# Fused pre-norm channel attention and top-1 expert FFN in raw Bass: looped two-stage pipeline, on-chip token ranking, indirect row scatter and block-wise expert pass

A Trainium2 kernel in raw Bass, reviewed for correctness before it was run.

## The reference

~~~python
import numpy as np
import jax
import jax.numpy as jnp
def _softmax(x, axis=-1):
    return jax.nn.softmax(x, axis=axis)
def _gelu(x):
    return jax.nn.gelu(x, approximate=True)
def _silu(x):
    return jax.nn.silu(x)
def _sigmoid(x):
    return jax.nn.sigmoid(x)
def _layernorm(x, axis=-1, eps=1e-05):
    m = jnp.mean(x, axis=axis, keepdims=True)
    v = jnp.var(x, axis=axis, keepdims=True)
    return (x - m) / jnp.sqrt(v + eps)
def _scatter_add(tgt, idx, src, axis=0):
    return tgt.at[idx].add(src)
def _segment_sum(src, seg, n):
    return jax.ops.segment_sum(src, seg, n)
kernel_name = 'mk_seq_preln_d1_jaxref_r8_9f2772'
def setup_inputs(seed: int=0):
    np.random.seed(seed)
    _w = jnp.asarray
    def _L0_attn_setup():
        import jax, jax.numpy as jnp
        import numpy as np
        NUM_HEADS = 1
        LN_EPS = 1e-05
        key = jax.random.key(seed)
        ks = jax.random.split(key, 4)
        B, L, D = (8, 512, 128)
        x = jax.random.normal(ks[0], (B, L, D), dtype=jnp.float32)
        qkv_w = jax.random.normal(ks[1], (3 * D, D), dtype=jnp.float32) * np.float32(np.sqrt(1.0 / D))
        qkv_b = jnp.zeros((3 * D,), dtype=jnp.float32)
        proj_w = jax.random.normal(ks[2], (D, D), dtype=jnp.float32) * np.float32(np.sqrt(1.0 / D))
        proj_b = jnp.zeros((D,), dtype=jnp.float32)
        return {'x': x, 'norm_w': jnp.ones((D,), dtype=jnp.float32), 'norm_b': jnp.zeros((D,), dtype=jnp.float32), 'qkv_w': qkv_w, 'qkv_b': qkv_b, 'proj_w': proj_w, 'proj_b': proj_b}
    _L0_attn_in = _L0_attn_setup()
    def _L0_ffn_setup():
        import jax, jax.numpy as jnp
        import numpy as np
        E, D, F = (8, 128, 512)
        B, S = (4, 256)
        def _layernorm(x, g, b, eps=1e-05):
            mu = jnp.mean(x, axis=-1, keepdims=True)
            var = jnp.var(x, axis=-1, keepdims=True)
            return (x - mu) * jax.lax.rsqrt(var + eps) * g + b
        key = jax.random.key(seed)
        ks = jax.random.split(key, 5)
        return {'input_features': jax.random.normal(ks[0], (B, S, D), jnp.float32), 'centroids': jax.random.normal(ks[1], (E, D), jnp.float32) * 0.1, 'ln_g': jnp.ones((E, D), jnp.float32), 'ln_b': jnp.zeros((E, D), jnp.float32), 'w1': jax.random.normal(ks[2], (E, F, D), jnp.float32) * (1.0 / np.sqrt(D).astype(np.float32)), 'b1': jnp.zeros((E, F), jnp.float32), 'w2': jax.random.normal(ks[3], (E, D, F), jnp.float32) * (1.0 / np.sqrt(F).astype(np.float32)), 'b2': jnp.zeros((E, D), jnp.float32)}
    _L0_ffn_in = _L0_ffn_setup()
    _d = {'L0_attn_x': _L0_attn_in['x'], 'L0_attn_norm_w': _L0_attn_in['norm_w'], 'L0_attn_norm_b': _L0_attn_in['norm_b'], 'L0_attn_qkv_w': _L0_attn_in['qkv_w'], 'L0_attn_qkv_b': _L0_attn_in['qkv_b'], 'L0_attn_proj_w': _L0_attn_in['proj_w'], 'L0_attn_proj_b': _L0_attn_in['proj_b'], 'L0_ffn_centroids': _L0_ffn_in['centroids'], 'L0_ffn_ln_g': _L0_ffn_in['ln_g'], 'L0_ffn_ln_b': _L0_ffn_in['ln_b'], 'L0_ffn_w1': _L0_ffn_in['w1'], 'L0_ffn_b1': _L0_ffn_in['b1'], 'L0_ffn_w2': _L0_ffn_in['w2'], 'L0_ffn_b2': _L0_ffn_in['b2']}
    _x0 = _d['L0_attn_x']
    _d['L0_attn_x'] = jax.random.normal(jax.random.fold_in(jax.random.key(seed), 1), (16, 256, 128), dtype=_x0.dtype)
    del _x0
    return _d
def reference(L0_attn_x, L0_attn_norm_w, L0_attn_norm_b, L0_attn_qkv_w, L0_attn_qkv_b, L0_attn_proj_w, L0_attn_proj_b, L0_ffn_centroids, L0_ffn_ln_g, L0_ffn_ln_b, L0_ffn_w1, L0_ffn_b1, L0_ffn_w2, L0_ffn_b2):
    def _L0_attn_ref(x, norm_w, norm_b, qkv_w, qkv_b, proj_w, proj_b):
        import jax, jax.numpy as jnp
        import numpy as np
        NUM_HEADS = 1
        LN_EPS = 1e-05
        B, L, D = x.shape
        H = NUM_HEADS
        mu = jnp.mean(x, axis=-1, keepdims=True)
        var = jnp.mean(jnp.square(x - mu), axis=-1, keepdims=True)
        h = (x - mu) / jnp.sqrt(var + LN_EPS) * norm_w + norm_b
        qkv = h @ qkv_w.T + qkv_b
        qkv = qkv.reshape(B * H, L // H, 3, D)
        q, k, v = (qkv[..., 0, :], qkv[..., 1, :], qkv[..., 2, :])
        scale = np.float32(1.0 / np.sqrt(L // H))
        w = jax.nn.softmax(jnp.einsum('ncq,nck->nqk', q, k * scale), axis=2)
        a = jnp.einsum('nqk,nck->ncq', w, v)
        a = a.reshape(B, L, D)
        return a @ proj_w.T + proj_b + x
    def _L0_ffn_ref(input_features, centroids, ln_g, ln_b, w1, b1, w2, b2):
        import jax, jax.numpy as jnp
        import numpy as np
        E, D, F = (8, 128, 512)
        B, S = (4, 256)
        def _layernorm(x, g, b, eps=1e-05):
            mu = jnp.mean(x, axis=-1, keepdims=True)
            var = jnp.var(x, axis=-1, keepdims=True)
            return (x - mu) * jax.lax.rsqrt(var + eps) * g + b
        Bf, Sf, Df = input_features.shape
        x = input_features.reshape(-1, Df)
        aff = x @ centroids.T
        assign = jnp.argmax(aff, axis=1)
        order = jnp.argsort(assign)
        xs = x[order]
        es = assign[order]
        alpha = jax.nn.sigmoid(jnp.take_along_axis(aff[order], es[:, None], axis=1))
        nE = centroids.shape[0]
        y = jnp.zeros_like(xs)
        for e in range(nE):
            h = _layernorm(xs, ln_g[e], ln_b[e])
            h = jax.nn.relu(h @ w1[e].T + b1[e])
            ye = xs + h @ w2[e].T + b2[e]
            y = y + jnp.where((es == e)[:, None], ye, 0.0)
        out_sorted = alpha * y + (1.0 - alpha) * xs
        inv = jnp.argsort(order)
        return out_sorted[inv].reshape(Bf, Sf, Df)
    x = L0_attn_x
    x = x + _L0_attn_ref(_layernorm(x, axis=-1), L0_attn_norm_w, L0_attn_norm_b, L0_attn_qkv_w, L0_attn_qkv_b, L0_attn_proj_w, L0_attn_proj_b)
    x = x + _L0_ffn_ref(_layernorm(x, axis=-1), L0_ffn_centroids, L0_ffn_ln_g, L0_ffn_ln_b, L0_ffn_w1, L0_ffn_b1, L0_ffn_w2, L0_ffn_b2)
    return x
_drawn_inputs = setup_inputs
def setup_inputs(seed=0):
    import zlib
    import numpy as np
    out = dict(_drawn_inputs(seed))
    spreads = {'L0_attn_norm_w': (1.0, 0.2),
     'L0_attn_norm_b': (0.0, 0.1),
     'L0_attn_qkv_b': (0.0, 0.1),
     'L0_attn_proj_b': (0.0, 0.1),
     'L0_ffn_ln_g': (1.0, 0.2),
     'L0_ffn_ln_b': (0.0, 0.41),
     'L0_ffn_b1': (0.0, 0.422),
     'L0_ffn_b2': (0.0, 0.305)}
    factors = {}
    for name, (base, spread) in spreads.items():
        noise = np.random.default_rng([zlib.crc32(name.encode()), seed]).standard_normal(out[name].shape)
        drawn = base * np.exp(spread * noise) if base else spread * noise
        out[name] = jnp.asarray(drawn.astype(out[name].dtype))
    for name, factor in factors.items():
        out[name] = (out[name] * factor).astype(out[name].dtype)
    return out
~~~

## The kernel

A first version; none has passed the check yet.

The kernel computes the whole layer in one launch. Both layer norms, the qkv bias and the projection bias are folded into weights by shifting each normalised row by one, so attention reduces to a Gram matrix per batch and a chain of 128-wide products. Each token is assigned to an expert, ranked with triangular matmuls and scattered with its scalars into a DRAM buffer grouped by expert. The FFN then runs over at most 39 blocks of 128 rows, each with one expert's weights, and scatters results back to token order. Five engines run software-pipelined loops ordered by hand-placed semaphores.

~~~python
from contextlib import ExitStack
import numpy as np
import concourse.bass as bass
from concourse import mybir
P = 128
D = 128
B, L = 16, 256
TOKENS = B * L
E, F = 8, 512
FC = F // P
TILES = TOKENS // P
ST = 4
STEPS = TILES // ST
AW = D + E
OW = AW + E
EPS = 1e-5
SCALE = 1.0 / 16.0
NBLK = TILES + E - 1
CAP = TOKENS + P
ROWS = E * CAP + P
C_HA, C_HB, C_SA, C_SB, C_AL, C_TOK = D, D + 1, D + 2, D + 3, D + 4, D + 5
RW = D + 6
NO_TOKEN = 1 << 20
ALU = mybir.AluOpType
ACT = mybir.ActivationFunctionType
AX = mybir.AxisListType
F32 = mybir.dt.float32
BF16 = mybir.dt.bfloat16
I32 = mybir.dt.int32
U32 = mybir.dt.uint32
A_W, A_P, A_C, A_G, A_B, A_COL = 0, 384, 512, 520, 528, 536
A_END = 539
K_DESC, K_ECAP = 0, ST * E
K_END = 2 * ST * E
T_BLK = 0
T_THR = T_BLK + NBLK * E
T_LOW = T_THR + E * TILES
T_B128 = T_LOW + E * E
T_ECAP = T_B128 + NBLK
T_END = T_ECAP + E
class Step:
    def __init__(self, i, c):
        self.i, self.c = i, c
        self.num = 2 * i + c
        self.par = c % 2
        self.turn = i + c // 2
    def is_first(self):
        return isinstance(self.i, int) and self.num == 0
    def since(self, k):
        return self.c >= k if not isinstance(self.i, int) else self.num >= k
    def plus(self, k):
        return Step(self.i, self.c + k)
class Chain:
    def __init__(self, eng, sem):
        self.eng, self.sem, self.count, self.turns = eng, sem, 0, None
    def link(self, ins):
        self.count += 1
        ins.then_inc(self.sem, 1)
        self.eng.wait_ge(self.sem, self.count if self.turns is None else self.turns * self.per + self.count)
    def loop(self, i, per):
        self.turns, self.per, self.before = i, per, self.count
    def end(self, turns):
        assert self.count - self.before == self.per, self.count - self.before
        self.turns, self.count = None, self.before + turns * self.per
def build(nc, x, attn_w, proj_w, qkv_b, w1, w2, b1, b2, const_f, const_b, ident, token_ids, table_c, filler, out):
    with ExitStack() as ctx:
        def sb(name, shape, dt=F32):
            return ctx.enter_context(nc.sbuf_tensor(name, shape, dt))
        def sem(name):
            return ctx.enter_context(nc.semaphore(name))
        scratch = nc.dram_tensor("rows_by_expert", [ROWS, RW], F32, kind="Internal").ap()
        bank = [ctx.enter_context(nc.psum_tensor(f"bank{k}", [P, 512], F32)) for k in range(6)]
        bank_o = ctx.enter_context(nc.psum_tensor("bank_o", [P, 2, 512], F32))
        ps_t, ps_c, ps_u, ps_s, ps_m, ps_g = bank
        ps_rank = ps_g[:, 288:288 + ST * E]
        ps_xt = [bank[0], bank[1]]
        ps_ha = [bank[2], bank[3]]
        ps_hb = [bank[4], bank[5]]
        ps_y = [bank_o[:, 0, :], bank_o[:, 1, :]]
        x_sb = sb("x_sb", [P, TILES * D])
        aw = sb("aw", [P, A_END])
        pw = sb("pw", [P, D])
        qb = sb("qb", [1, 3 * D])
        w1_sb = sb("w1_sb", [P, E * F])
        w2_sb = sb("w2_sb", [P, E * FC * D])
        b1_sb = sb("b1_sb", [P, E * FC])
        b2_sb = sb("b2_sb", [P, E * D])
        cf = sb("cf", [P, K_END])
        cb = sb("cb", [P, 2 * P], BF16)
        tokid = sb("tokid", [P, TILES], I32)
        tc = sb("tc", [1, T_END])
        fill_sb = sb("fill_sb", [P, RW])
        tri, ones_b = cb[:, 0:P], cb[:, P:2 * P]
        one_d = sb("one_d", [P, P])
        mhalf = sb("mhalf", [P, TILES])
        kcon = sb("kcon", [P, 7, TILES])
        mone = sb("mone", [P, ST])
        nbw = sb("nbw", [P, 1])
        nb_t = sb("nb_t", [P, P])
        pb_t = sb("pb_t", [P, P])
        wt = sb("wt", [P, 3 * D])
        wv = sb("wv", [P, D])
        ic = sb("ic", [P, AW])
        pt = sb("pt", [P, AW])
        pbias = sb("pbias", [P, AW])
        wq_t, wk_t = wt[:, 0:D], wt[:, D:2 * D]
        idt = ic[:, 0:D]
        bn1 = sb("bn1", [P, TILES, 6])
        bn2 = [sb(f"bn2_{k}", [P, ST, 6]) for k in range(2)]
        mom = sb("mom", [P, 6, TILES])
        r1 = sb("r1", [P, TILES])
        rho = sb("rho", [P, TILES])
        hbias = sb("hbias", [P, TILES])
        xs1 = sb("xs1", [P, TILES])
        mr1 = sb("mr1", [P, TILES])
        rfac = sb("rfac", [P, TILES])
        mom2 = sb("mom2", [P, 8, ST])
        rs2 = sb("rs2", [P, 2, ST])
        sc2 = sb("sc2", [P, 3, ST])
        xh = [sb(f"xh_{k}", [P, ST, D]) for k in range(2)]
        xt = [sb(f"xt_{k}", [P, ST * D]) for k in range(2)]
        c_sb = sb("c_sb", [P, 2 * D])
        u_sb = sb("u_sb", [P, 2 * D])
        w_sb = sb("w_sb", [P, 2, D])
        wn_sb = sb("wn_sb", [P, 2, D])
        m_sb = sb("m_sb", [P, 2 * AW])
        g_sb = sb("g_sb", [P, 2, OW])
        smax = sb("smax", [P, 2])
        nmax = sb("nmax", [P, 2])
        den = sb("den", [P, 2])
        rden = sb("rden", [P, 2])
        rows = [sb(f"rows_{k}", [P, ST, RW]) for k in range(2)]
        aff0 = sb("aff0", [P, ST, E])
        aff = sb("aff", [P, ST, E])
        amax = [sb(f"amax_{k}", [P, ST]) for k in range(2)]
        hit = sb("hit", [P, ST, E])
        val = sb("val", [P, ST, E])
        first = sb("first", [P, ST])
        onehot = [sb(f"onehot_{k}", [P, ST, E], BF16) for k in range(2)]
        osum = sb("osum", [P, E])
        acc = [sb(f"acc_{k}", [P, E], BF16) for k in range(2)]
        pos = sb("pos", [P, ST, E])
        posh = sb("posh", [P, ST, E])
        posf = sb("posf", [P, ST])
        slot = [sb(f"slot_{k}", [P, ST], U32) for k in range(2)]
        nlog = [sb(f"nlog_{k}", [P, ST]) for k in range(2)]
        eneg = [sb(f"eneg_{k}", [P, ST]) for k in range(2)]
        epos = sb("epos", [P, ST])
        cnt = sb("cnt", [1, E])
        over = sb("over", [1, E, TILES])
        nblk = sb("nblk", [1, E])
        low = sb("low", [1, E, E])
        cum = sb("cum", [1, E])
        past = sb("past", [1, NBLK, E])
        pastn = sb("pastn", [1, NBLK, E])
        bex = sb("bex", [1, NBLK])
        bcum = sb("bcum", [1, NBLK])
        bst = sb("bst", [1, NBLK])
        bst2 = sb("bst2", [1, NBLK])
        frow_f = sb("frow_f", [1, E])
        fill_row = sb("fill_row", [1, E], I32)
        blk_row = sb("blk_row", [1, NBLK], I32)
        blk_exp = sb("blk_exp", [1, NBLK], I32)
        rin = sb("rin", [P, NBLK * RW])
        hn = [sb(f"hn_{k}", [P, D]) for k in range(2)]
        ht = [sb(f"ht_{k}", [P, P]) for k in range(2)]
        w1_now = [sb(f"w1_now_{k}", [P, F]) for k in range(2)]
        hid = [sb(f"hid_{k}", [P, FC, P]) for k in range(2)]
        base = [sb(f"base_{k}", [P, D]) for k in range(2)]
        base2 = [sb(f"base2_{k}", [P, D]) for k in range(2)]
        ob = [sb(f"ob_{k}", [P, D]) for k in range(2)]
        tix = [sb(f"tix_{k}", [P, 1], U32) for k in range(2)]
        x_in = [sem(f"x_in_{k}") for k in range(2)]
        aw_in, const_in, w1_in, w2_in, small_in = (sem(n) for n in ("aw_in", "const_in", "w1_in", "w2_in", "small_in"))
        set_ready, prep_in, prep_mm, prep_ready = (sem(n) for n in ("set_ready", "prep_in", "prep_mm", "prep_ready"))
        dve_own, pool_own, pool_set = sem("dve_own"), sem("pool_own"), sem("pool_set")
        settled = sem("settled")
        stats1, h_scalars, x1_scalars, xh_ready = sem("stats1"), sem("h_scalars"), sem("x1_scalars"), sem("xh_ready")
        c_done, t_done, u_done, s_done, m_done, g_done, o_done = (sem(n) for n in (
            "c_done", "t_done", "u_done", "s_done", "m_done", "g_done", "o_done"))
        c_ready, xt_ready, u_ready, m_ready, g_ready = (sem(n) for n in (
            "c_ready", "xt_ready", "u_ready", "m_ready", "g_ready"))
        nmax_ready, exp_done, wn_ready = sem("nmax_ready"), sem("exp_done"), sem("wn_ready")
        x1_ready, o_read, stats2, onehot_ready = sem("x1_ready"), sem("o_read"), sem("stats2"), sem("onehot_ready")
        amax_ready = sem("amax_ready")
        acc_ready, rank_done, slot_ready = sem("acc_ready"), sem("rank_done"), sem("slot_ready")
        nlog_ready, eneg_ready = sem("nlog_ready"), sem("eneg_ready")
        row_scalars = sem("row_scalars")
        stored = [sem(f"stored_{k}") for k in range(2)]
        total_done, fill_ready, table_ready, fill_done = (sem(n) for n in (
            "total_done", "fill_ready", "table_ready", "fill_done"))
        row_in = [sem(f"row_in_{k}") for k in range(2)]
        hn_ready, xt2_done, ht_ready, l1_done, relu_a, relu_b = (sem(n) for n in (
            "hn_ready", "xt2_done", "ht_ready", "l1_done", "relu_a", "relu_b"))
        base_ready, base_used, l2_done, ob_ready, tix_ready = (sem(n) for n in (
            "base_ready", "base_used", "l2_done", "ob_ready", "tix_ready"))
        w1_ready = sem("w1_ready")
        out_done = [sem(f"out_done_{k}") for k in range(2)]
        block = ctx.enter_context(nc.Block())
        def x_tile(st, t):
            return x_sb[:, bass.ds(st.num * (ST * D) + t * D, D)]
        LOOP = (STEPS - 2) // 2
        def slots(eng, body, chain=None, per=0):
            body(Step(0, 0))
            body(Step(0, 1))
            with eng.Fori(0, LOOP) as i:
                if chain:
                    chain.loop(i, per)
                body(Step(i, 2))
                body(Step(i, 3))
            if chain:
                chain.end(LOOP)
            for c in range(2 + 2 * LOOP, STEPS + 2):
                body(Step(0, c))
        def within(st, first, last):
            lo, hi = (st.num, st.num) if isinstance(st.i, int) else (st.c, st.c + 2 * (LOOP - 1))
            assert (first <= lo and hi <= last) or hi < first or lo > last, (first, last, lo, hi)
            return first <= lo and hi <= last
        BLOOP = (NBLK - 3) // 2
        def blocks(eng, body):
            body(Step(0, 0))
            with eng.Fori(0, BLOOP) as i:
                body(Step(i, 1))
                body(Step(i, 2))
            for c in range(1 + 2 * BLOOP, NBLK + 1):
                body(Step(0, c))
        def has(st, last):
            return not isinstance(st.i, int) or st.num <= last
        def settle(eng):
            eng.sem_inc(settled, 1)
        def expert(eng, st):
            return eng.value_load(blk_exp[0:1, bass.ds(st.num, 1)], min_val=0, max_val=E - 1)
        @block.sync
        def _(sp):
            sp.dma_start(aw[:], attn_w).then_inc(aw_in, 16)
            with sp.Fori(0, STEPS // 2) as i:
                for k in range(2):
                    sp.wait_ge(x_in[k], 16 * i)
                    src = x[:, bass.ds((2 * i + k) * 2, 2)]
                    dst = x_sb[:, bass.ds((2 * i + k) * (ST * D), ST * D)].rearrange("p (n a) -> p n a", n=2)
                    sp.dma_start(dst, src).then_inc(x_in[k], 16)
            sp.wait_ge(const_in, 16 * 6)
            sp.dma_start(scratch[E * CAP:E * CAP + P, :], fill_sb[:]).then_inc(fill_done, 16)
            sp.wait_ge(fill_ready, 1)
            with sp.Fori(0, E) as e:
                r = sp.value_load(fill_row[0:1, bass.ds(e, 1)], min_val=0, max_val=ROWS - P)
                sp.dma_start(scratch[bass.ds(r, P), :], fill_sb[:]).then_inc(fill_done, 16)
            sp.wait_ge(fill_done, 16 * (E + 1))
            for k in range(2):
                sp.wait_ge(stored[k], 16 * ST * STEPS // 2)
            sp.wait_ge(table_ready, 1)
            def load(st):
                if not has(st, NBLK - 1):
                    return
                sp.wait_ge(row_in[st.par], 16 * st.turn)
                r = sp.value_load(blk_row[0:1, bass.ds(st.num, 1)], min_val=0, max_val=ROWS - P)
                sp.dma_start(rin[:, bass.ds(st.num * RW, RW)], scratch[bass.ds(r, P), :]).then_inc(row_in[st.par], 16)
            blocks(sp, load)
            sp.wait_ge(out_done[0], 16 * ((NBLK + 1) // 2))
            sp.wait_ge(out_done[1], 16 * (NBLK // 2))
        @block.gpsimd
        def _(pool):
            own = Chain(pool, pool_own)
            pool.memset(mhalf[:], -0.5)
            for n, v in enumerate([0.5, 1.0 / D, 0.25, EPS, 0.0, -1.0, 1.0]):
                pool.memset(kcon[:, n, :], v)
            pool.memset(mone[:], -1.0).then_inc(pool_set, 1)
            pool.wait_ge(pool_set, 1)
            def kc(n, width):
                return kcon[:, n, 0:width]
            def moments(bn, m, width):
                pool.tensor_tensor(m[:, 2, :], bn[:, :, 1], bn[:, :, 4], ALU.add)
                pool.tensor_tensor(m[:, 3, :], bn[:, :, 2], bn[:, :, 5], ALU.add)
                own.link(pool.tensor_tensor(m[:, 4, :], bn[:, :, 1], bn[:, :, 4], ALU.subtract))
                pool.tensor_tensor(m[:, 0, :], m[:, 2, :], kc(0, width), ALU.mult)
                pool.tensor_tensor(m[:, 3, :], m[:, 3, :], kc(1, width), ALU.mult)
                own.link(pool.tensor_tensor(m[:, 5, :], m[:, 4, :], kc(2, width), ALU.mult))
                own.link(pool.tensor_tensor(m[:, 4, :], m[:, 4, :], m[:, 5, :], ALU.mult))
                own.link(pool.tensor_tensor(m[:, 1, :], m[:, 3, :], m[:, 4, :], ALU.add))
            def scalars1():
                pool.wait_ge(stats1, STEPS)
                moments(bn1[:], mom, TILES)
                mean, var = mom[:, 0, :], mom[:, 1, :]
                pool.tensor_scalar(mom[:, 2, :], var, EPS, None, ALU.add)
                own.link(pool.tensor_scalar(mom[:, 3, :], var, 1.0 + EPS, EPS * EPS, ALU.mult, ALU.add))
                own.link(pool.tensor_tensor(rho[:], mom[:, 3, :], mhalf[:], ALU.pow))
                own.link(pool.tensor_tensor(mom[:, 4, :], mean, rho[:], ALU.mult))
                pool.tensor_scalar(hbias[:], mom[:, 4, :], -1.0, 1.0, ALU.mult, ALU.add).then_inc(h_scalars, 1)
                own.link(pool.tensor_tensor(r1[:], mom[:, 2, :], mhalf[:], ALU.pow))
                pool.tensor_tensor(mr1[:], mean, r1[:], ALU.mult)
                pool.tensor_scalar(xs1[:], r1[:], 1.0, None, ALU.add)
                own.link(pool.tensor_tensor(mom[:, 5, :], mom[:, 3, :], rho[:], ALU.mult))
                own.link(pool.tensor_tensor(rfac[:], mom[:, 5, :], xs1[:], ALU.mult))
                pool.drain().then_inc(x1_scalars, 1)
            def scalars2(st):
                pool.wait_ge(stats2, st.num + 1)
                r, k = rows[st.par], st.par
                moments(bn2[k][:], mom2, ST)
                mean, var = mom2[:, 0, :], mom2[:, 1, :]
                own.link(pool.tensor_tensor(mom2[:, 6, :], var, kc(3, ST), ALU.add))
                own.link(pool.tensor_tensor(mom2[:, 5, :], mom2[:, 6, :], kc(3, ST), ALU.mult))
                own.link(pool.tensor_tensor(mom2[:, 7, :], mom2[:, 5, :], var, ALU.add))
                own.link(pool.tensor_tensor(rs2[:], mom2[:, 6:8, :], mhalf[:, 0:2 * ST].rearrange("p (a t) -> p a t", a=2), ALU.pow))
                pool.wait_ge(amax_ready, st.num + 1)
                pool.tensor_tensor(sc2[:, 0, :], rs2[:, 0, :], amax[k][:], ALU.mult)
                pool.tensor_tensor(sc2[:, 1, :], mean, rs2[:, 1, :], ALU.mult)
                own.link(pool.tensor_tensor(sc2[:, 2, :], mean, rs2[:, 0, :], ALU.mult))
                pool.tensor_tensor(nlog[k][:], sc2[:, 0, :], kc(5, ST), ALU.mult).then_inc(nlog_ready, 1)
                own.link(pool.tensor_tensor(sc2[:, 2, :], sc2[:, 2, :], mr1[:, bass.ds(st.num * ST, ST)], ALU.add))
                pool.tensor_tensor(r[:, :, C_SB], sc2[:, 2, :], kc(5, ST), ALU.mult)
                pool.tensor_copy(r[:, :, C_HA], rs2[:, 1, :])
                pool.tensor_scalar(r[:, :, C_HB], sc2[:, 1, :], -1.0, None, ALU.mult)
                pool.tensor_scalar(r[:, :, C_SA], rs2[:, 0, :], 1.0, None, ALU.add).then_inc(row_scalars, 1)
            def store_rows(st):
                k = st.par
                pool.wait_ge(eneg_ready, st.num + 1)
                own.link(pool.tensor_tensor(epos[:], eneg[k][:], kc(6, ST), ALU.add))
                own.link(pool.tensor_tensor(rows[k][:, :, C_AL], epos[:], mone[:], ALU.pow))
                pool.wait_ge(slot_ready, st.num + 1)
                pool.wait_ge(row_scalars, st.num + 1)
                settle(pool)
                for t in range(ST):
                    pool.indirect_dma_start(scratch, bass.IndirectOffsetOnAxis(ap=slot[k][:, t:t + 1], axis=0),
                                            rows[k][:, t, :], None).then_inc(stored[k], 16)
            scalars1()
            def body(st):
                if within(st, 2, STEPS + 1):
                    store_rows(st.plus(-2))
                if within(st, 1, STEPS):
                    scalars2(st.plus(-1))
            slots(pool, body, own, 24)
            def give(st):
                if not st.is_first():
                    b = st.plus(-1)
                    pool.wait_ge(out_done[b.par], 16 * b.turn)
                    settle(pool)
                    pool.tensor_copy(tix[b.par][:], rin[:, bass.ds(b.num * RW + C_TOK, 1)].bitcast(U32)).then_inc(tix_ready, 1)
                    pool.wait_ge(tix_ready, b.num + 1)
                    pool.wait_ge(ob_ready, b.num + 1)
                    settle(pool)
                    pool.indirect_dma_start(out, bass.IndirectOffsetOnAxis(ap=tix[b.par][:], axis=0), ob[b.par][:], None,
                                            bounds_check=TOKENS - 1, oob_is_err=False).then_inc(out_done[b.par], 16)
            pool.wait_ge(row_in[0], 16)
            blocks(pool, give)
        @block.scalar
        def _(act):
            act.dma_start(cf[:], const_f).then_inc(const_in, 16)
            act.dma_start(ic[:, 0:D], ident).then_inc(const_in, 16)
            act.dma_start(cb[:], const_b).then_inc(const_in, 16)
            act.dma_start(tokid[:], token_ids).then_inc(const_in, 16)
            act.dma_start(tc[:], table_c).then_inc(const_in, 16)
            act.dma_start(fill_sb[:], filler).then_inc(const_in, 16)
            act.dma_start(pw[:], proj_w).then_inc(small_in, 16)
            act.dma_start(qb[:], qkv_b).then_inc(small_in, 16)
            act.dma_start(b1_sb[:], b1).then_inc(w1_in, 16)
            act.dma_start(w1_sb[:], w1).then_inc(w1_in, 16)
            act.dma_start(b2_sb[:], b2.partition_broadcast(P)).then_inc(w2_in, 16)
            act.dma_start(w2_sb[:], w2).then_inc(w2_in, 16)
            def normalise(st):
                if st.is_first():
                    act.wait_ge(h_scalars, 1)
                if st.since(1):
                    act.wait_ge(t_done, st.num - 1)
                for t in range(ST):
                    col = st.num * ST + t
                    last = act.activation(xh[st.par][:, t, :], x_tile(st, t), ACT.Identity,
                                          bias=hbias[:, bass.ds(col, 1)], scale=rho[:, bass.ds(col, 1)])
                last.then_inc(xh_ready, 1)
            def body(st):
                if within(st, 2, STEPS + 1):
                    q = st.plus(-2)
                    act.wait_ge(nlog_ready, q.num + 1)
                    act.activation(eneg[q.par][:], nlog[q.par][:], ACT.Exp).then_inc(eneg_ready, 1)
                if within(st, 0, STEPS - 1):
                    normalise(st)
                    act.wait_ge(c_done, st.num + 1)
                    act.wait_ge(u_done, st.num)
                    act.copy(c_sb[:], ps_c[:, 0:2 * D]).then_inc(c_ready, 1)
                if within(st, 1, STEPS):
                    act.wait_ge(m_done, st.num)
                    act.wait_ge(g_done, st.num - 1)
                    act.copy(m_sb[:], ps_m[:, 0:2 * AW]).then_inc(m_ready, 1)
                if within(st, 0, STEPS - 1):
                    act.wait_ge(t_done, st.num + 1)
                    if st.since(1):
                        act.wait_ge(o_done, st.num - 1)
                    act.copy(xt[st.par][:], ps_t[:]).then_inc(xt_ready, 1)
                    act.wait_ge(nmax_ready, st.num + 1)
                    act.wait_ge(wn_ready, st.num)
                    for b in range(2):
                        last = act.activation(w_sb[:, b, :], ps_s[:, b * D:(b + 1) * D], ACT.Exp, bias=nmax[:, b:b + 1],
                                              scale=SCALE, accum_out=den[:, b:b + 1])
                    last.then_inc(exp_done, 1)
            slots(act, body)
            def turn(st):
                act.wait_ge(xt2_done, st.num + 1)
                if st.since(1):
                    act.wait_ge(l1_done, st.num - 1)
                settle(act)
                e = expert(act, st)
                act.activation(ht[st.par][:], ps_xt[st.par][:, 0:P], ACT.Identity, bias=aw[:, bass.ds(e + A_B, 1)],
                               scale=aw[:, bass.ds(e + A_G, 1)]).then_inc(ht_ready, 1)
            def block_body(st):
                if st.is_first():
                    turn(st)
                if has(st.plus(1), NBLK - 1):
                    turn(st.plus(1))
                if has(st, NBLK - 1):
                    row = st.num * RW
                    if st.since(1):
                        act.wait_ge(base_used, st.num - 1)
                    act.activation(base[st.par][:], rin[:, bass.ds(row, D)], ACT.Identity, bias=rin[:, bass.ds(row + C_SB, 1)],
                                   scale=rin[:, bass.ds(row + C_SA, 1)]).then_inc(base_ready, 1)
                    act.wait_ge(l1_done, st.num + 1)
                    if st.since(1):
                        act.wait_ge(l2_done, st.num - 1)
                    settle(act)
                    e = expert(act, st)
                    for c in range(2):
                        last = act.activation(hid[st.par][:, c, :], ps_ha[st.par][:, c * P:(c + 1) * P], ACT.Relu,
                                              bias=b1_sb[:, bass.ds(e * FC + c, 1)])
                    last.then_inc(relu_a, 1)
            act.wait_ge(table_ready, 1)
            act.wait_ge(row_in[0], 16)
            act.wait_ge(w1_in, 32)
            blocks(act, block_body)
        @block.vector
        def _(dve):
            own = Chain(dve, dve_own)
            dve.memset(one_d[:], 1.0 / D)
            dve.memset(acc[0][:], 0.0)
            dve.wait_ge(aw_in, 16)
            own.link(dve.tensor_tensor(nbw[:], aw[:, A_COL + 1:A_COL + 2], aw[:, A_COL:A_COL + 1], ALU.subtract))
            dve.tensor_scalar(nb_t[:], one_d[:], nbw[:], None, ALU.mult)
            dve.tensor_scalar(pb_t[:], one_d[:], aw[:, A_COL + 2:A_COL + 3], None, ALU.mult).then_inc(prep_in, 1)
            dve.wait_ge(prep_mm, 1)
            dve.scalar_tensor_tensor(out=wt[:], in0=aw[:, 0:3 * D], scalar=aw[:, A_COL:A_COL + 1], in1=bank[0][:, 0:3 * D],
                                     op0=ALU.mult, op1=ALU.add).then_inc(prep_in, 1)
            dve.wait_ge(prep_mm, 2)
            dve.tensor_tensor(ic[:, D:AW], aw[:, A_C:A_C + E], bank[1][:, 0:E], ALU.subtract).then_inc(prep_in, 1)
            dve.tensor_copy(pt[:, 0:D], aw[:, A_P:A_P + D])
            dve.wait_ge(prep_in, 3)
            for b in range(2):
                dve.tensor_copy(g_sb[:, b, AW:OW], ic[:, D:AW])
            dve.wait_ge(prep_mm, 3)
            dve.tensor_copy(wv[:], bank[2][:, 0:D])
            dve.wait_ge(prep_mm, 4)
            dve.tensor_copy(pbias[:], bank[3][:, 0:AW])
            dve.tensor_copy(pt[:, D:AW], bank[4][:, 0:E]).then_inc(prep_ready, 1)
            dve.wait_ge(prep_ready, 1)
            dve.wait_ge(const_in, 16 * 6)
            with dve.Fori(0, STEPS // 2) as i:
                for k in range(2):
                    st = Step(i, k)
                    dve.wait_ge(x_in[k], 16 * (i + 1))
                    for t in range(ST):
                        last = dve.bn_stats(bn1[:, bass.ds(st.num * ST + t, 1), :].rearrange("p a s -> p (a s)"), x_tile(st, t))
                    last.then_inc(stats1, 1)
            def softmax_max(st):
                dve.wait_ge(s_done, st.num + 1)
                own.link(dve.tensor_reduce(smax[:], ps_s[:, 0:2 * D].rearrange("p (b k) -> p b k", b=2), AX.X, ALU.max))
                dve.wait_ge(exp_done, st.num)
                dve.tensor_scalar(nmax[:], smax[:], -SCALE, None, ALU.mult).then_inc(nmax_ready, 1)
            def softmax_weights(st):
                dve.wait_ge(exp_done, st.num + 1)
                own.link(dve.reciprocal(rden[:], den[:]))
                dve.wait_ge(m_done, st.num)
                for b in range(2):
                    last = dve.tensor_scalar(wn_sb[:, b, :], w_sb[:, b, :], rden[:, b:b + 1], None, ALU.mult)
                last.then_inc(wn_ready, 1)
            def residual(st):
                k = st.par
                r = rows[k]
                dve.wait_ge(o_done, st.num + 1)
                dve.wait_ge(stored[k], 16 * ST * st.turn)
                for t in range(ST):
                    col = st.num * ST + t
                    last = dve.scalar_tensor_tensor(out=r[:, t, 0:D], in0=x_tile(st, t), scalar=xs1[:, bass.ds(col, 1)],
                                                    in1=bank_o[:, t // 2, (t % 2) * OW:(t % 2) * OW + D],
                                                    op0=ALU.mult, op1=ALU.add)
                last.then_inc(x1_ready, 1)
                both = bank_o[:, :, 0:2 * OW].rearrange("p b (j c) -> p b j c", j=2)
                tiles = "p (b j) c -> p b j c"
                fac = rfac[:, bass.ds(st.num * ST, ST)].rearrange("p (b j) -> p b j", b=2).unsqueeze(3).to_broadcast([P, 2, 2, E])
                own.link(dve.tensor_tensor(aff0[:].rearrange(tiles, b=2), both[:, :, :, AW:OW], fac, ALU.mult))
                dve.tensor_tensor(aff[:].rearrange(tiles, b=2), both[:, :, :, D:AW], aff0[:].rearrange(tiles, b=2),
                                  ALU.add).then_inc(o_read, 1)
                dve.tensor_copy(r[:, :, C_TOK].bitcast(I32), tokid[:, bass.ds(st.num * ST, ST)])
                dve.wait_ge(x1_ready, st.num + 1)
                for t in range(ST):
                    last = dve.bn_stats(bn2[k][:, t, :], r[:, t, 0:D])
                last.then_inc(stats2, 1)
                dve.wait_ge(o_read, st.num + 1)
                dve.tensor_reduce(amax[k][:], aff[:], AX.X, ALU.max).then_inc(amax_ready, 1)
                dve.wait_ge(amax_ready, st.num + 1)
                own.link(dve.tensor_tensor(hit[:], aff[:], amax[k][:].unsqueeze(2).to_broadcast([P, ST, E]), ALU.is_equal))
                desc = cf[:, K_DESC:K_DESC + ST * E].rearrange("p (t e) -> p t e", t=ST)
                own.link(dve.tensor_tensor(val[:], hit[:], desc, ALU.mult))
                own.link(dve.tensor_reduce(first[:], val[:], AX.X, ALU.max))
                dve.tensor_tensor(onehot[k][:], desc, first[:].unsqueeze(2).to_broadcast([P, ST, E]),
                                  ALU.is_equal).then_inc(onehot_ready, 1)
                dve.wait_ge(onehot_ready, st.num + 1)
                own.link(dve.tensor_reduce(osum[:], onehot[k][:].rearrange("p t e -> p e t"), AX.X, ALU.add))
                dve.wait_ge(rank_done, st.num)
                dve.tensor_tensor(acc[1 - k][:], acc[k][:], osum[:], ALU.add).then_inc(acc_ready, 1)
            def places(st):
                k = st.par
                dve.wait_ge(rank_done, st.num + 1)
                flat = "p t e -> p (t e)"
                own.link(dve.tensor_tensor(pos[:].rearrange(flat), ps_rank, cf[:, K_ECAP:K_ECAP + ST * E], ALU.add))
                own.link(dve.tensor_tensor(posh[:], pos[:], onehot[k][:], ALU.mult))
                own.link(dve.tensor_reduce(posf[:], posh[:], AX.X, ALU.add))
                dve.tensor_copy(slot[k][:], posf[:]).then_inc(slot_ready, 1)
            def body(st):
                if within(st, 0, STEPS - 1):
                    dve.wait_ge(u_done, st.num + 1)
                    dve.wait_ge(s_done, st.num)
                    dve.tensor_copy(u_sb[:], ps_u[:, 0:2 * D]).then_inc(u_ready, 1)
                if within(st, 1, STEPS):
                    dve.wait_ge(g_done, st.num)
                    dve.wait_ge(o_done, st.num - 1)
                    dve.tensor_tensor(g_sb[:, :, 0:AW], ps_g[:, 0:2 * AW].rearrange("p (b c) -> p b c", b=2),
                                      pbias[:].unsqueeze(1).to_broadcast([P, 2, AW]), ALU.add).then_inc(g_ready, 1)
                if within(st, 0, STEPS - 1):
                    softmax_max(st)
                if within(st, 2, STEPS + 1):
                    places(st.plus(-2))
                if within(st, 0, STEPS - 1):
                    softmax_weights(st)
                if within(st, 1, STEPS):
                    if st.c == 1 and isinstance(st.i, int):
                        dve.wait_ge(x1_scalars, 1)
                    residual(st.plus(-1))
            slots(dve, body, own, 20)
            dve.wait_ge(total_done, 1)
            own.link(dve.tensor_copy(cnt[:], bank[0][0:1, 0:E]))
            own.link(dve.tensor_tensor(frow_f[:], cnt[:], tc[:, T_ECAP:T_ECAP + E], ALU.add))
            dve.tensor_copy(fill_row[:], frow_f[:]).then_inc(fill_ready, 1)
            thr = tc[:, T_THR:T_THR + E * TILES].rearrange("p (e j) -> p e j", e=E)
            own.link(dve.tensor_tensor(over[:], cnt[:].unsqueeze(2).to_broadcast([1, E, TILES]), thr, ALU.is_gt))
            own.link(dve.tensor_reduce(nblk[:], over[:], AX.X, ALU.add))
            lower = tc[:, T_LOW:T_LOW + E * E].rearrange("p (e j) -> p e j", e=E)
            own.link(dve.tensor_tensor(low[:], nblk[:].unsqueeze(1).to_broadcast([1, E, E]), lower, ALU.mult))
            own.link(dve.tensor_reduce(cum[:], low[:], AX.X, ALU.add))
            blk = tc[:, T_BLK:T_BLK + NBLK * E].rearrange("p (b e) -> p b e", b=NBLK)
            own.link(dve.tensor_tensor(past[:], blk, cum[:].unsqueeze(1).to_broadcast([1, NBLK, E]), ALU.is_ge))
            own.link(dve.tensor_tensor(pastn[:], past[:], nblk[:].unsqueeze(1).to_broadcast([1, NBLK, E]), ALU.mult))
            own.link(dve.tensor_reduce(bex[:], past[:], AX.X, ALU.add))
            own.link(dve.tensor_reduce(bcum[:], pastn[:], AX.X, ALU.add))
            own.link(dve.scalar_tensor_tensor(out=bst[:], in0=bcum[:], scalar=-float(P), in1=tc[:, T_B128:T_B128 + NBLK],
                                              op0=ALU.mult, op1=ALU.add))
            own.link(dve.scalar_tensor_tensor(out=bst2[:], in0=bex[:], scalar=float(CAP), in1=bst[:], op0=ALU.mult, op1=ALU.add))
            own.link(dve.tensor_scalar(blk_row[:], bst2[:], float(E * CAP), None, ALU.min))
            dve.tensor_scalar(blk_exp[:], bex[:], float(E - 1), None, ALU.min).then_inc(table_ready, 1)
            def whiten(st):
                dve.wait_ge(row_in[st.par], 16 * (st.turn + 1))
                if st.since(1):
                    dve.wait_ge(xt2_done, st.num - 1)
                row = st.num * RW
                dve.tensor_scalar(hn[st.par][:], rin[:, bass.ds(row, D)], rin[:, bass.ds(row + C_HA, 1)],
                                  rin[:, bass.ds(row + C_HB, 1)], ALU.mult, ALU.add).then_inc(hn_ready, 1)
            def fetch_w1(st):
                e = expert(dve, st)
                if st.since(1):
                    dve.wait_ge(l1_done, st.num - 1)
                dve.tensor_copy(w1_now[st.par][:], w1_sb[:, bass.ds(e * F, F)]).then_inc(w1_ready, 1)
            def block_body(st):
                if st.is_first():
                    whiten(st)
                    whiten(st.plus(1))
                    fetch_w1(st)
                if has(st.plus(1), NBLK - 1):
                    fetch_w1(st.plus(1))
                if has(st.plus(2), NBLK - 1):
                    whiten(st.plus(2))
                if has(st, NBLK - 1):
                    e = expert(dve, st)
                    dve.wait_ge(l1_done, st.num + 1)
                    if st.since(1):
                        dve.wait_ge(l2_done, st.num - 1)
                    for c in range(2, FC):
                        last = dve.tensor_scalar(hid[st.par][:, c, :], ps_hb[st.par][:, (c - 2) * P:(c - 1) * P],
                                                 b1_sb[:, bass.ds(e * FC + c, 1)], 0.0, ALU.add, ALU.max)
                    last.then_inc(relu_b, 1)
                    dve.wait_ge(base_ready, st.num + 1)
                    if st.since(1):
                        dve.wait_ge(ob_ready, st.num - 1)
                    dve.scalar_tensor_tensor(out=base2[st.par][:], in0=b2_sb[:, bass.ds(e * D, D)],
                                             scalar=rin[:, bass.ds(st.num * RW + C_AL, 1)], in1=base[st.par][:],
                                             op0=ALU.mult, op1=ALU.add).then_inc(base_used, 1)
                if not st.is_first():
                    b = st.plus(-1)
                    dve.wait_ge(l2_done, b.num + 1)
                    dve.wait_ge(base_used, b.num + 1)
                    dve.wait_ge(out_done[b.par], 16 * b.turn)
                    dve.scalar_tensor_tensor(out=ob[b.par][:], in0=ps_y[b.par][:, 0:D],
                                             scalar=rin[:, bass.ds(b.num * RW + C_AL, 1)], in1=base2[b.par][:],
                                             op0=ALU.mult, op1=ALU.add).then_inc(ob_ready, 1)
            dve.wait_ge(w1_in, 32)
            dve.wait_ge(w2_in, 32)
            dve.wait_ge(table_ready, 1)
            blocks(dve, block_body)
        @block.tensor
        def _(pe):
            def mm(out, lhs, rhs, start=True, stop=True):
                return pe.matmul(out, lhs, rhs, start=start, stop=stop)
            pe.wait_ge(prep_in, 1)
            pe.wait_ge(small_in, 32)
            mm(bank[0][:, 0:3 * D], nb_t[:], aw[:, 0:3 * D], stop=False)
            mm(bank[0][:, 0:3 * D], one_d[0:1, :], qb[:], start=False).then_inc(prep_mm, 1)
            mm(bank[1][:, 0:E], one_d[:], aw[:, A_C:A_C + E]).then_inc(prep_mm, 1)
            pe.wait_ge(const_in, 16 * 6)
            pe.wait_ge(prep_in, 3)
            pe.transpose(bank[2][:, 0:D], wt[:, 2 * D:3 * D], idt).then_inc(prep_mm, 1)
            mm(bank[3][:, 0:AW], pb_t[:], ic[:])
            mm(bank[4][:, 0:E], pw[:], ic[:, D:AW]).then_inc(prep_mm, 1)
            pe.wait_ge(prep_ready, 1)
            def body(st):
                k = st.par
                if within(st, 0, STEPS - 1):
                    pe.wait_ge(xh_ready, st.num + 1)
                    pe.wait_ge(c_ready, st.num)
                    for b in range(2):
                        for j in range(2):
                            h = xh[k][:, 2 * b + j, :]
                            last = mm(ps_c[:, b * D:(b + 1) * D], h, h, start=(j == 0), stop=(j == 1))
                    last.then_inc(c_done, 1)
                if within(st, 1, STEPS):
                    pe.wait_ge(wn_ready, st.num)
                    pe.wait_ge(m_ready, st.num - 1)
                    for b in range(2):
                        last = mm(ps_m[:, b * AW:(b + 1) * AW], wn_sb[:, b, :], pt[:])
                    last.then_inc(m_done, 1)
                if within(st, 0, STEPS - 1):
                    pe.wait_ge(xt_ready, st.num)
                    for t in range(ST):
                        last = pe.transpose(ps_t[:, t * P:(t + 1) * P], xh[k][:, t, :], idt)
                    last.then_inc(t_done, 1)
                    pe.wait_ge(c_ready, st.num + 1)
                    pe.wait_ge(u_ready, st.num)
                    for b in range(2):
                        last = mm(ps_u[:, b * D:(b + 1) * D], c_sb[:, b * D:(b + 1) * D], wk_t)
                    last.then_inc(u_done, 1)
                if within(st, 1, STEPS):
                    pe.wait_ge(m_ready, st.num)
                    pe.wait_ge(g_ready, st.num - 1)
                    if st.since(2):
                        pe.wait_ge(slot_ready, st.num - 2)
                    mm(ps_g[:, 0:2 * AW], wv[:], m_sb[:]).then_inc(g_done, 1)
                if within(st, 2, STEPS + 1):
                    q = st.plus(-2)
                    oh = onehot[q.par][:].rearrange("p t e -> p (t e)")
                    pe.wait_ge(onehot_ready, q.num + 1)
                    pe.wait_ge(acc_ready, q.num + 1)
                    if within(st, 1, STEPS):
                        pe.wait_ge(g_ready, st.num)
                    mm(ps_rank, tri, oh, stop=False)
                    for t in range(1, ST):
                        mm(ps_rank[:, t * E:ST * E], ones_b, oh[:, 0:(ST - t) * E], start=False, stop=False)
                    mm(ps_rank, ones_b, acc[q.par][:].unsqueeze(1).to_broadcast([P, ST, E]), start=False).then_inc(rank_done, 1)
                if within(st, 0, STEPS - 1):
                    pe.wait_ge(u_ready, st.num + 1)
                    pe.wait_ge(exp_done, st.num)
                    mm(ps_s[:, 0:2 * D], wq_t, u_sb[:]).then_inc(s_done, 1)
                if within(st, 1, STEPS):
                    q = st.plus(-1)
                    pe.wait_ge(g_ready, st.num)
                    pe.wait_ge(xt_ready, st.num)
                    pe.wait_ge(o_read, st.num - 1)
                    pe.wait_ge(x1_ready, st.num - 1)
                    for t in range(ST):
                        last = mm(bank_o[:, t // 2, (t % 2) * OW:(t % 2 + 1) * OW], xt[q.par][:, t * P:(t + 1) * P],
                                  g_sb[:, t // 2, :])
                    last.then_inc(o_done, 1)
            slots(pe, body)
            pe.wait_ge(acc_ready, STEPS)
            mm(bank[0][:, 0:E], ones_b, acc[0][:]).then_inc(total_done, 1)
            def turn(st):
                pe.wait_ge(hn_ready, st.num + 1)
                if st.since(1):
                    pe.wait_ge(ht_ready, st.num - 1)
                pe.transpose(ps_xt[st.par][:, 0:P], hn[st.par][:], idt).then_inc(xt2_done, 1)
            def block_body(st):
                if st.is_first():
                    turn(st)
                if has(st.plus(1), NBLK - 1):
                    turn(st.plus(1))
                if has(st, NBLK - 1):
                    pe.wait_ge(ht_ready, st.num + 1)
                    pe.wait_ge(w1_ready, st.num + 1)
                    if st.since(1):
                        pe.wait_ge(relu_a, st.num - 1)
                        pe.wait_ge(relu_b, st.num - 1)
                    for c in range(FC):
                        half = ps_ha if c < 2 else ps_hb
                        last = mm(half[st.par][:, (c % 2) * P:(c % 2 + 1) * P], w1_now[st.par][:, c * P:(c + 1) * P], ht[st.par][:])
                    last.then_inc(l1_done, 1)
                if not st.is_first():
                    b = st.plus(-1)
                    e = expert(pe, b)
                    pe.wait_ge(relu_a, b.num + 1)
                    pe.wait_ge(relu_b, b.num + 1)
                    if b.since(1):
                        pe.wait_ge(ob_ready, b.num - 1)
                    for c in range(FC):
                        last = mm(ps_y[b.par][:, 0:D], hid[b.par][:, c, :], w2_sb[:, bass.ds((e * FC + c) * D, D)],
                                  start=(c == 0), stop=(c == FC - 1))
                    last.then_inc(l2_done, 1)
            pe.wait_ge(table_ready, 1)
            pe.wait_ge(w2_in, 32)
            blocks(pe, block_body)
def kernel(L0_attn_x, L0_attn_norm_w, L0_attn_norm_b, L0_attn_qkv_w, L0_attn_qkv_b, L0_attn_proj_w, L0_attn_proj_b,
           L0_ffn_centroids, L0_ffn_ln_g, L0_ffn_ln_b, L0_ffn_w1, L0_ffn_b1, L0_ffn_w2, L0_ffn_b2):
    import concourse.bacc as bacc
    from concourse.bass_utils import run_bass_kernel_spmd
    f = np.float32
    attn_w = np.concatenate(
        [L0_attn_qkv_w.T, L0_attn_proj_w.T, L0_ffn_centroids.T, L0_ffn_ln_g.T, L0_ffn_ln_b.T,
         L0_attn_norm_w[:, None], L0_attn_norm_b[:, None], L0_attn_proj_b[:, None]], axis=1)
    arrays = {
        "x": np.reshape(L0_attn_x, (B, P, 2, D)).transpose(1, 0, 2, 3).reshape(P, B, 2 * D),
        "attn_w": attn_w,
        "proj_w": L0_attn_proj_w,
        "qkv_b": L0_attn_qkv_b[None, :],
        "w1": L0_ffn_w1.transpose(2, 0, 1).reshape(D, E * F),
        "w2": L0_ffn_w2.reshape(E, D, FC, P).transpose(3, 0, 2, 1).reshape(P, E * FC * D),
        "b1": L0_ffn_b1.reshape(E * FC, P).T,
        "b2": L0_ffn_b2.reshape(E * D),
    }
    import ml_dtypes
    eight = np.arange(E)
    const_f = np.zeros((P, K_END), f)
    const_f[:, K_DESC:K_DESC + ST * E] = np.tile(E - eight, ST)
    const_f[:, K_ECAP:K_ECAP + ST * E] = np.tile(eight * CAP, ST)
    p, m = np.arange(P)[:, None], np.arange(P)[None, :]
    const_b = np.concatenate([p < m, np.ones((P, P))], axis=1).astype(ml_dtypes.bfloat16)
    tile = np.arange(TILES)[None, :]
    filler = np.zeros((P, RW), np.int32)
    filler[:, C_TOK] = NO_TOKEN
    table = np.zeros((1, T_END), f)
    table[0, T_BLK:T_BLK + NBLK * E] = np.repeat(np.arange(NBLK), E)
    table[0, T_THR:T_THR + E * TILES] = np.tile(np.arange(TILES) * P, E)
    table[0, T_LOW:T_LOW + E * E] = (eight[None, :] <= eight[:, None]).reshape(-1)
    table[0, T_B128:T_B128 + NBLK] = np.arange(NBLK) * P
    table[0, T_ECAP:T_ECAP + E] = eight * CAP
    arrays.update({
        "const_f": const_f, "const_b": const_b, "ident": np.eye(P, dtype=f),
        "token_ids": (tile // 2 * L + 2 * p + tile % 2).astype(np.int32),
        "table_c": table, "filler": filler.view(f),
    })
    nc = bacc.Bacc("TRN2", target_bir_lowering=False, num_devices=1)
    feed, args = {}, []
    for name, a in arrays.items():
        a = np.ascontiguousarray(a)
        feed[f"in_{name}"] = a
        args.append(nc.dram_tensor(f"in_{name}", a.shape, mybir.dt.from_np(a.dtype), kind="ExternalInput").ap())
    args.append(nc.dram_tensor("out", (TOKENS, D), F32, kind="ExternalOutput").ap())
    build(nc, *args)
    r = run_bass_kernel_spmd(nc, [feed], core_ids=[0])
    return np.reshape(r.results[0]["out"], (B, L, D))
~~~

## The check

The check is the build for the chip, then a run in the instruction-level simulator with its race detector on. The run must end, and the outputs must be finite and agree with the reference within bounds. The ways it can end:

A. it passes
B. a data race: two accesses to the same memory (SBUF, PSUM or DRAM) that nothing orders, a PSUM bank conflict among them
C. a semaphore race: a wait that different increments can meet, or an increment or clear that is not ordered with a wait and can change what the wait sees
D. deadlock or hang: instructions wait on each other for ever, whether the build finds the cycle, the simulator stops, or the run times out
E. NaN or inf turns up in an output or on the way
F. wrong values: finite, but they differ from the reference by more than the check allows
G. a read of memory that was never written or still holds another tile's data, or an access out of bounds
H. the build refuses the kernel: no space, an operand or instruction that the hardware rules do not allow, or a check of the builder such as low-precision accumulation
I. the chip stops the program with an error

## The review, before the run

**Loop bookkeeping.**
- `slots` covers steps 0, 1, 2..7, 8 and 9. `blocks` covers 0, 1..36 and 37..39.
- Links per Pool body are 2 + 10, so 24 per trip. Links per DVE body are 1 + 3 + 1 + 5, so 20 per trip. Both match the asserted `per`.
- `turn` for `Step(i,1)` is i and for `Step(i,2)` is i+1, which matches the count of earlier same-parity steps.

**A guard that misfires.** In the block loop, `b = st.plus(-1)` becomes `Step(i,0)`. Then `b.since(1)` is false, so `pe.wait_ge(ob_ready, b.num - 1)` is dropped for every even block there. PE could then overwrite `ps_y[0]` while DVE still reads block b-2. However, PE also waits `relu_b >= b.num + 1`. DVE issues relu(b) in body(b), after the `ob` read of b-2 in body(b-1). In-order completion on DVE closes the hazard, and the dropped wait is redundant.

**PSUM, attention phase.**
- `ps_g` and `ps_rank` share bank 5. The g matmul waits `slot_ready >= n-2`, and the rank group waits `g_ready >= n`. At step 9, `acc_ready >= 8` follows the last conflicting `places` read.
- The PSUM page says a start clears written-bits across the whole bank. Groups sharing a bank run strictly one after another, so no partial sum is lost.
- `ps_s` is read by DVE, then by ACT after `nmax_ready`; PE rewrites it after `exp_done`.
- `bank_o` is guarded by `o_read` and `x1_ready`.
- FFN reuse of all eight banks follows `table_ready` and the earlier ready waits.

**SBUF reuse.**
- `xh` waits `t_done`, `xt` waits `o_done`, `wn_sb` waits `m_done`, `u_sb` waits `s_done`.
- `rows`, `bn2`, `amax`, `onehot` and `slot` are protected directly or transitively by `stored[k] >= 64*turn`.
- `acc[1-k]` waits `rank_done`.
- Pool copies `rin[b]` into `tix` before waiting for `ob_ready >= b+1`. It already holds `ob_ready >= b`, which follows `whiten(b)` and its `row_in` wait. Block 0 has an explicit wait.
- ACT's read of `rin` is ordered through `row_in`, `hn_ready` and `xt2_done`.

**Semaphores.**
- `stored` reaches 4·4·16 = 256, `fill_done` reaches 144, and `out_done` reaches 320 and 304. All match their waits.
- DMAs sharing a semaphore are either awaited as a total or chained.
- `settled` is never waited on.

**Deadlock.** Tracing body(n) on all engines finds every wait met by an earlier stage or an earlier body. Block-phase prefetches (`turn(st+1)`, `whiten(st+2)`) need only earlier work.

**Routing.** At most 32 + 7 = 39 blocks are needed. Each expert's tail is filled with 128 rows, so a partial block reads no unwritten DRAM. Spare blocks read the filler at `E*CAP`. Filler token 2^20 is dropped by `bounds_check`.

**Arithmetic.**
- `rho = (var(1+eps)+eps²)^-0.5` is the exact composition of the two norms.
- The +1 shift makes each row sum to D, so biases spread as 1/D are recovered.
- Centred centroids, `rfac = xs1/rho`, alpha and the final `C_SA`/`C_SB` terms reproduce the reference.
- bf16 counts reach at most 32 and are exact. A near-tie expert flip is unlikely in fp32.

**Space and operands.** SBUF use is roughly 125 KiB per partition, and PSUM uses all eight banks. DVE instructions take one PSUM tensor input at most. PSUM patterns have three free dimensions at most.

**Least trusted place.** The concurrent indirect writes into `scratch` and `out` deserve the least trust. Four stores per step, the filler DMAs and both output parities overlap in time and are disjoint only by address. A checker that charges an indirect write to the whole tensor would call this a race. Next come builder limits: Pool `pow`, the broadcast 3-D `acc` operand against a 2-D output, and several register addresses in one instruction.

Chances: A 0.55, B 0.14, C 0.04, D 0.04, E 0.02, F 0.06, G 0.04, H 0.10, I 0.01.
Forecast: A

## The result

The version passed the check.

## Why

No earlier try is shown and no run left a part out, so the pass covers the whole kernel, and each point below rests on reading the lines.

**Bank 5, shared by `ps_g` and `ps_rank`.** In body n, PE writes g for step n-1 behind `pe.wait_ge(slot_ready, st.num - 2)`. That count means `places` has finished with step n-3, the last rank result in the bank. The rank group for step n-2 then waits `g_ready >= n`, so DVE has read g first. Body 9 issues no g, and there `acc_ready >= 8` does the work, because `places` for step 6 comes before `residual` for step 7 in DVE's body 8. The slot wait is a second guard: earlier in body n PE has waited `wn_ready >= n`, and in DVE's body n-1 `places` for step n-3, with its linked waits, comes before the `softmax_weights` that brings `wn_ready` to n.

**The wait that drops out.** In the block loop, `Step(i,1).plus(-1)` is `Step(i,0)`, so `b.since(1)` is false. The line `pe.wait_ge(ob_ready, b.num - 1)` is then not emitted for even blocks 0 to 34. PE still waits `relu_b >= b + 1`. DVE issues that relu in body b, after the `ob` instruction of block b-2 in body b-1. Only DVE's own order stands between that read of `ps_y[0]` and PE's write. Had `ob` for b-2 been placed after the relu of block b, nothing would have protected the bank.

**Chain counts in the loops.** Pool makes 2 + 10 links per body and DVE 1 + 3 + 1 + 5. Two bodies give 24 and 20, as in `slots(pool, body, own, 24)` and `slots(dve, body, own, 20)`. `Chain.end` asserts the total of a loop trip, so an extra link in a loop body would stop the build.

**DMA semaphores.** `row_in`, `stored` and `out_done` have one semaphore per parity. A load waits `16 * st.turn` before reusing its semaphore, so its earlier load has fully landed. The Trainium skill's page "DMA: Bandwidth & Descriptors" explains the risk: two transfers in flight on one semaphore can fill each other's count. The four stores of a step do share one, but readers wait only for the full 64 per turn.

**Disjoint writes.** `CAP = TOKENS + P` leaves room for an expert with all 4096 tokens plus 128 filler rows, exactly 4224. With `CAP = TOKENS`, the filler of a full expert would reach the next expert's region. The filler DMAs do not wait for the last row stores. They are kept apart only by address, and SP waits for both before any block load.

**Unused blocks and numbers.** Since `NBLK = TILES + E - 1` is 39, every partial block fits. Spare blocks are clamped by `ALU.min` to `E * CAP`, which the first filler DMA wrote. Their token, `1 << 20`, exceeds `bounds_check=TOKENS - 1`. Each `acc` entry is a count of at most 32, exact in bf16. `first` takes the largest of `E - index`, so a tie goes to the lowest expert, as in `argmax`.

**Not settled.** The pass does not show whether the race detector compares indirect writes by actual address. It does not show whether the `settle` increments are needed, or how close any token came to changing expert. Variants without these lines were not run.

## On a chip

A chip run would test whether VectorE's order alone protects `ps_y[0]` where the `ob_ready` wait is missing; the Trainium skill's page "PSUM — Partial Sum Buffer" says VectorE's queue is strict FIFO and that two engines meeting in one bank and quadrant raise an error and can give wrong data. The accuracy of `pow` on GpSimd and of the Exp table on silicon is also open, since no chip run is shown.

## The review in hindsight

The forecast was right, and the deciding step was not stopping at the `b.since(1)` misfire. The review found that the wait disappears for even blocks, then looked for a second path and named it: "DVE issues relu(b) in body(b), after the `ob` read of b-2 in body(b-1)." Counting the links per body and working out body 9 for bank 5 were equally concrete.

Two places are thinner than the rest. The deadlock paragraph says every wait is met, with no trip worked out. "`settled` is never waited on" is true but leaves open why the increments sit just before register loads, indirect stores and the copy into `tix`.

The review named DVE's in-order completion only for `ps_y`. The copy into `C_TOK` carries no increment of its own and reaches Pool only through later DVE increments, so it rests on the same order. The doubt about overlapping scatters was fairly placed, and the detector reported nothing there.

## What to carry to other kernels

When a step helper serves both unrolled and looped trips, evaluate each guard for the symbolic step and list which waits are really emitted. If one is missing, look for another semaphore that implies it and check that path against the other engine's instruction order; emitting the wait is the safer mend. When two results share a PSUM bank, write out the counts for the last trips too, where one of the two writers no longer runs. For regions kept apart only by address, test the size constant with the fullest case.
